# A change to a kernel

A Trainium2 kernel in raw Bass. Each change is traced through the code before it is run; then its result is given, and at the end why.

## The inputs

From the reference program:

~~~python
kernel_name = 'mk_xattn_ffn_d4_seqx_r4_22c72f'
~~~

The reference program's inputs, by name, type and shape:

~~~text
x: float32 [8, 256, 256]
ctx_768: float32 [8, 256, 192]
mask_BxS2_bf1: bool [8, 256]
L0_xattn_Wq: float32 [256, 256]
L0_xattn_Wk: float32 [192, 256]
L0_xattn_Wv: float32 [192, 256]
L0_xattn_Wo: float32 [256, 256]
L0_ffn_Wr: float32 [256, 8]
L0_ffn_W1: float32 [8, 256, 1024]
L0_ffn_W2: float32 [8, 1024, 256]
L1_xattn_Wv: float32 [128, 256]
L1_xattn_bv: float32 [128]
L1_xattn_Wt: float32 [128, 192]
L1_xattn_bt: float32 [128]
L1_ffn_wqkv: float32 [2, 256, 1536]
L1_ffn_q_scale: float32 [2, 64]
L1_ffn_k_scale: float32 [2, 64]
L1_ffn_wo: float32 [2, 512, 256]
L1_ffn_ln_g: float32 [2, 256]
L1_ffn_ln_b: float32 [2, 256]
L1_ffn_w1: float32 [2, 256, 1364]
L1_ffn_b1: float32 [2, 1364]
L1_ffn_w2: float32 [2, 682, 256]
L1_ffn_b2: float32 [2, 256]
L2_xattn_Wq: float32 [256, 256]
L2_xattn_bq: float32 [256]
L2_xattn_Wk: float32 [192, 256]
L2_xattn_bk: float32 [256]
L2_xattn_Wv: float32 [192, 256]
L2_xattn_bv: float32 [256]
L2_xattn_Wo: float32 [256, 256]
L2_xattn_bo: float32 [256]
L2_xattn_scale: float32 [1]
L2_ffn_Wg: float32 [256, 8]
L2_ffn_W1: float32 [8, 256, 1024]
L2_ffn_b1: float32 [8, 1024]
L2_ffn_W2: float32 [8, 1024, 256]
L2_ffn_b2: float32 [8, 256]
L2_ffn_Ws1: float32 [256, 1024]
L2_ffn_bs1: float32 [1024]
L2_ffn_Ws2: float32 [1024, 256]
L2_ffn_bs2: float32 [256]
L3_xattn_Wq: float32 [256, 256]
L3_xattn_Wk: float32 [192, 256]
L3_xattn_Wv: float32 [192, 256]
L3_xattn_Wo: float32 [256, 256]
L3_xattn_bo: float32 [256]
L3_ffn_router_weight: float32 [16, 256]
L3_ffn_router_bias: float32 [16]
L3_ffn_w_gate: float32 [16, 128, 256]
L3_ffn_w_up: float32 [16, 128, 256]
L3_ffn_w_down: float32 [16, 256, 128]
~~~

## The kernel

This version passes the check below. Parts that the changes do not touch are left out, as marked.

~~~python
from contextlib import ExitStack
import numpy as np
import concourse.bass as bass
# ... lines 4 to 9 stand in the diff
AX_X = mybir.AxisListType.X
ds = bass.ds
P = 128
B, S, D = 8, 256, 256
T = B * S
NT = T // P
KD = D // P
DC = 192
KC = [P, DC - P]
GROUP = 512
NG = T // GROUP
TPG = GROUP // P
EPS = 1e-5
HUGE = 1e30
HEADS, HD, SLOT = 16, 16, 32
# ... lines 25 to 31 stand in the diff
E3, I3, NGRP3, TOPG3, TOPK3, SCALED3 = 16, 128, 4, 2, 4, 2.5
HSIM = 128
DEPTH, LH, LD, WIN = 2, 8, 64, 128
INNER = LH * LD
HID = int(D * 4 * 2 / 3)
HC_FF = -(-HID // P)
HPAD = HC_FF * P
QK_SCALE = 8.0
# ... lines 40 to 46 stand in the diff
        self.sem, self.base = sem, base
    def __call__(self, n):
        return self.sem, self.base + n
    def spent(self, n):
        self.base += n
class Steps:
    def __init__(self, count, i=0, per=0):
        self.count, self.at, self.n = count, i * per, 0
    def mark(self, ins):
        self.n += 1
        return ins.then_inc(self.count.sem, 1)
    def settle(self, eng):
        eng.wait_ge(*self.count(self.at + self.n))
    def link(self, eng, ins):
        self.mark(ins)
        self.settle(eng)
class Core:
    def __init__(self, nc, ctx, dram):
        self.nc, self.ctx, self.dram, self.counts, self.tensors = nc, ctx, dram, {}, 0
# ... lines 66 to 72 left out
        self.ident = self.sb("ident", [P, P])
        self.ones = self.sb("ones", [P, P])
        self.half = self.sb("pow_half", [P, 2, P])
        self.ps = ctx.enter_context(nc.psum_tensor("ps", [P, 8, 512], F32))
    def sb(self, name, shape, dt=F32, ctx=None):
        self.tensors += 1
        return (ctx or self.ctx).enter_context(self.nc.sbuf_tensor(f"{name}_{self.tensors}", shape, dt))
    def sig(self, name):
        return self.counts[name]
def load_phase(c):
    nc, loaded, set_up = c.nc, c.sig("loaded"), c.sig("set_up")
    with nc.Block() as block:
        @block.vector
        def _(dve):
            for name in SIGNALS:
                if name != "set_up":
                    dve.sem_inc(c.sig(name).sem, 1)
        @block.sync
        def _(sp):
            for name, dst in (("x", c.x), ("ctxT", c.ctxT), ("ident", c.ident)):
                sp.dma_start(dst[:], c.dram[name]).then_inc(loaded.sem, 16)
            sp.wait_ge(*loaded(48))
        @block.gpsimd
        def _(pool):
            nc.gpsimd.memset(c.ones[:], 1.0).then_inc(set_up.sem, 1)
            nc.gpsimd.memset(c.half[:, 0], 0.5).then_inc(set_up.sem, 1)
            nc.gpsimd.memset(c.half[:, 1], -0.5).then_inc(set_up.sem, 1)
            pool.sem_inc(set_up.sem, 1)
            pool.wait_ge(*set_up(3))
    loaded.spent(48)
    set_up.spent(3)
def store_phase(c):
    nc, stored = c.nc, c.sig("stored")
    with nc.Block() as block:
        @block.sync
        def _(sp):
            sp.dma_start(c.dram["out"], c.x[:]).then_inc(stored.sem, 16)
            sp.wait_ge(*stored(16))
    stored.spent(16)
def norm_phase(c, pieces, keep=False, transposed=True, affine=None):
# ... lines 113 to 117 left out
    with ctx:
# ... lines 119 to 125 left out
        def _(dve):
# ... lines 127 to 140 left out
            nc.vector.tensor_scalar(var[:], total[:], 1.0 / D, EPS, ALU.mult, ALU.add).then_inc(variance.sem, 1)
# ... lines 142 to 164 left out
        if transposed:
# ... lines 166 to 176 left out
            def _(act):
                with act.Fori(0, NT // 2) as i:
                    for s in range(2):
                        cols = ds((2 * i + s) * P, P)
                        act.wait_ge(*turned(2 * i + s + 1))
                        if affine is None:
                            ins = nc.scalar.copy(c.xT[:, :, cols], c.ps[:, s, 0:D].rearrange("p (k t) -> p k t", k=KD))
                        else:
                            for k in range(KD):
                                ins = nc.scalar.activation(c.xT[:, k, cols], c.ps[:, s, k * P:(k + 1) * P],
                                                           ACT.Identity, scale=affine[:, 0, k:k + 1],
                                                           bias=affine[:, 1, k:k + 1])
                        ins.then_inc(put.sem, 1)
    stepped.spent(count[0])
    for sgn, n in ((variance, 1), (powered, 1), (normed, NT)):
        sgn.spent(n)
    if transposed:
        turned.spent(NT)
        put.spent(NT)
    if keep:
# ... lines 197 to 221 stand in the diff
        if masked:
# ... lines 223 to 258 stand in the diff
                    w = slice(ch * P, (ch + 1) * P)
                    for kk in range(KD):
                        nc.tensor.matmul(bank[:, 0:S], wq[:, kk, w], c.xT[:, kk, cols_of],
                                         start=(kk == 0), stop=(kk == KD - 1))
                    for kk, rows_k in enumerate(KC):
                        ins = nc.tensor.matmul(bank[:, S:2 * S], wk[0:rows_k, kk, w], ctxk[0:rows_k, kk, cols_of],
                                               start=(kk == 0), stop=(kk == 1 and not masked))
                    if masked:
                        ins = nc.tensor.matmul(bank[:, S:2 * S], rowsel[:], mbias[:, cols_of], start=False, stop=True)
                    ins.then_inc(qk_proj.sem, 1)
                pe.wait_ge(*staged(i + 1))
                for kt in range(2):
                    bank = c.ps[:, 6 + kt]
                    if biased:
                        nc.tensor.matmul(bank[:, 0:D], c.ones[0:1, :], rows[:, 0], start=True, stop=False)
                    for kk, rows_k in enumerate(KC):
                        ins = nc.tensor.matmul(bank[:, 0:D], cst[0:rows_k, kk, kt * P:(kt + 1) * P], wv[0:rows_k, kk],
                                               start=(kk == 0 and not biased), stop=(kk == 1))
# ... lines 277 to 294 stand in the diff
                    if ch < 2:
                        pe.wait_ge(*qk_put(CHUNKS * i + CHUNKS))
                    else:
# ... lines 298 to 373 stand in the diff
            step.n = 1
            dve.wait_ge(*mstep(1))
            dve.wait_ge(*loaded(16 * n_loads))
            if masked:
                step.link(dve, nc.vector.tensor_copy(mask[:], mask8[:]))
                step.mark(nc.vector.tensor_tensor(ctxk[:, 0], c.ctxT[:, 0], mask[:], ALU.mult))
                step.mark(nc.vector.tensor_tensor(ctxk[0:KC[1], 1], c.ctxT[0:KC[1], 1], mask[0:KC[1]], ALU.mult))
                step.link(dve, nc.vector.tensor_reduce(anyk[:], mask[:].rearrange("p (b s) -> p b s", b=B), AX_X,
                                                       ALU.max))
                step.link(dve, nc.vector.tensor_scalar(mbias[:], mask[0:1], -1.0, HUGE, ALU.add, ALU.mult))
# ... lines 384 to 397 stand in the diff
                                          c.ps[:, 6 + kt, 0:D].rearrange("p (h d) -> p h d", h=HEADS)
# ... lines 399 to 432 stand in the diff
    other, own = v.unsqueeze(2).to_broadcast(shape), v.unsqueeze(3).to_broadcast(shape)
    step.mark(nc.vector.tensor_tensor(gt, other, own, ALU.is_gt))
    step.link(dve, nc.vector.tensor_tensor(eq, other, own, ALU.is_equal))
    step.link(dve, nc.vector.tensor_tensor(eq, eq, tri.unsqueeze(1).to_broadcast(shape), ALU.mult))
    step.link(dve, nc.vector.tensor_tensor(gt, gt, eq, ALU.add))
    step.link(dve, nc.vector.tensor_reduce(rank, gt, AX_X, ALU.add))
def logits_on_pe(c, pe, wr, lgT, n, made, copied, lg_bank=2):
    nc = c.nc
    for g in range(NG):
        if g >= 2:
            pe.wait_ge(*copied(g - 1))
# ... lines 444 to 449 left out
        ins = nc.tensor.transpose(c.ps[:, lg_bank, t * n:(t + 1) * n], lgT[0:n, t * P:(t + 1) * P],
                                  c.ident[0:n, 0:n])
    ins.then_inc(made.sem, 1)
def softmax_router(c, tag, cw, top, passed=None):
    nc, ctx = c.nc, ExitStack()
    loaded, made, copied, step_s = c.sig("weights_in"), c.sig("logits"), c.sig("logitsT_put"), c.sig("dve_step")
    shifted, exped, chosen, counted = c.sig("shifted"), c.sig("exped"), c.sig("chosen"), c.sig("counted")
    with ctx:
        def sb(name, shape):
            return c.sb("ro_" + name, shape, F32, ctx)
# ... lines 460 to 464 left out
        before, run = sb("before", [P, 2, NT, E]), sb("run", [P, NT, E])
# ... lines 466 to 469 left out
        def _(sp):
            sp.dma_start(wr[:], c.dram[tag + "wr"]).then_inc(loaded.sem, 16)
            sp.dma_start(tri[:], c.dram["tri8"].partition_broadcast(P)).then_inc(loaded.sem, 16)
            sp.dma_start(upto[:], c.dram["upto"]).then_inc(loaded.sem, 16)
# ... lines 474 to 484 left out
        def _(act):
            for g in range(NG):
                act.wait_ge(*made(g + 1))
                nc.scalar.copy(lgT[0:E, g * GROUP:(g + 1) * GROUP], c.ps[0:E, g % 2, :]).then_inc(copied.sem, 1)
            act.wait_ge(*shifted(1))
            nc.scalar.activation(pr[:].rearrange("p t e -> p (t e)"), v[:].rearrange("p t e -> p (t e)"),
                                 ACT.Exp).then_inc(exped.sem, 1)
        @block.vector
        def _(dve):
# ... lines 494 to 500 left out
            dve.wait_ge(*exped(1))
# ... lines 502 to 546 left out
def expert_phases(c, tag):
    nc, ctx, first = c.nc, ExitStack(), tag == "L0f_"
    n_exp = E if first else E + 1
    loads = 2 if first else 4
    w_in, h_done, h_put = [c.sig("even_expert_in"), c.sig("odd_expert_in")], c.sig("h_done"), c.sig("h_put")
    y_done, y_added, used, passing = c.sig("y_done"), c.sig("y_added"), c.sig("expert_used"), c.sig("dve_step")
    with ctx:
# ... lines 554 to 569 left out
        def _(sp):
            def load(e, par):
                parts = [(w1[:, par], "w1"), (w2[:, par], "w2")]
                parts += [] if first else [(b1[:, par], "b1"), (b2[:, par], "b2")]
                for dst, name in parts:
                    sp.dma_start(dst, c.dram[tag + name][ds(e, 1)].squeeze(0)).then_inc(w_in[par].sem, 16)
# ... lines 576 to 585 left out
        def _(pe):
            def expert(e, par, pair):
                with pe.Fori(0, NG) as g:
                    n = e * NG + g
                    pe.wait_ge(*w_in[par](pair * 16 * loads + 16 * loads))
# ... lines 591 to 601 left out
                    pe.wait_ge(*y_added(TPG * n))
                    for tt in range(TPG):
# ... lines 604 to 609 left out
                        ins.then_inc(y_done.sem, 1)
                pe.wait_ge(*y_added(TPG * NG * (e + 1)))
# ... lines 612 to 614 left out
        def _(act):
            def expert(e, par, pair):
                with act.Fori(0, NG) as g:
                    n = e * NG + g
                    for f in range(FC):
                        if not first and f == 0:
                            act.wait_ge(*w_in[par](pair * 16 * loads + 16 * loads))
                        act.wait_ge(*h_done(FC * n + f + 1))
                        nc.scalar.activation(h[:, f], c.ps[:, f % 2, :], ACT.Relu if first else ACT.Silu,
                                             bias=0.0 if first else b1[:, par, f:f + 1]).then_inc(h_put.sem, 1)
            experts(act, expert)
        @block.vector
        def _(dve):
            if first:
                with dve.Fori(0, NT) as t:
                    xt = c.x[:, ds(t, 1)].squeeze(1)
                    nc.vector.scalar_tensor_tensor(xt, c.xn[:, ds(t, 1)].squeeze(1), passed[:, ds(t, 1)], xt, ALU.mult,
                                                   ALU.add).then_inc(passing.sem, 1)
                dve.wait_ge(*passing(NT))
            def expert(e, par, pair):
                with dve.Fori(0, NG) as g:
                    n = e * NG + g
                    dve.wait_ge(*y_added(TPG * n))
                    for tt in range(TPG):
                        dve.wait_ge(*y_done(TPG * n + tt + 1))
                        xt = c.x[:, ds(g * TPG + tt, 1)].squeeze(1)
                        weight = cw[:].rearrange("p t e -> p (t e)")[:, ds((g * TPG + tt) * n_exp + e, 1)]
                        nc.vector.scalar_tensor_tensor(xt, c.ps[:, 2 + tt, 0:D], weight, xt, ALU.mult, ALU.add
                                                       ).then_inc(y_added.sem, 1)
# ... lines 644 to 653 left out
def grouped_router(c, cw):
    nc, ctx = c.nc, ExitStack()
    loaded, made, copied, step_s = c.sig("weights_in"), c.sig("logits"), c.sig("logitsT_put"), c.sig("dve_step")
    scored = c.sig("exped")
    n, per = E3, E3 // NGRP3
    with ctx:
        def sb(name, shape):
            return c.sb("gr_" + name, shape, F32, ctx)
        wr, lgT = sb("wr", [P, KD, n]), sb("lgT", [P, T])
        tri4, tri16, bias = sb("tri4", [P, per, per]), sb("tri16", [P, n, n]), sb("bias", [P, 1, n])
# ... lines 664 to 669 left out
        def _(sp):
            sp.dma_start(wr[:], c.dram["L3f_wr"]).then_inc(loaded.sem, 16)
            sp.dma_start(tri4[:], c.dram["tri4"].partition_broadcast(P)).then_inc(loaded.sem, 16)
# ... lines 673 to 731 left out
def grouped_experts(c):
# ... lines 733 to 735 left out
    y_done, y_added = c.sig("y_done"), c.sig("y_added")
    WE = 2 * KD * I3 + D
    with ctx:
# ... lines 739 to 789 left out
        def _(dve):
            with dve.Fori(0, E3 // 2) as i:
                for par in range(2):
# ... lines 793 to 798 left out
                    def add(g):
# ... lines 800 to 812 left out
    for sgn in w_in:
# ... lines 814 to 819 left out
def similarity_phase(c):
    nc, ctx = c.nc, ExitStack()
    loaded, staged, projected, put = c.sig("weights_in"), c.sig("ctx_staged"), c.sig("qk_proj"), c.sig("qk_put")
    squared, summed, rooted = c.sig("squared"), c.sig("sq_summed"), c.sig("rooted")
    dotted, added, step_s = c.sig("y_done"), c.sig("y_added"), c.sig("dve_step")
    with ctx:
        def sb(name, shape):
            return c.sb("si_" + name, shape, F32, ctx)
# ... lines 828 to 838 left out
        def _(pe):
            pe.wait_ge(*loaded(32))
            with pe.Fori(0, H) as i:
                for s in range(2):
                    bank = c.ps[:, s, :]
                    pe.wait_ge(*squared(2 * i))
                    cols = ds((2 * i + s) * S, S)
# ... lines 846 to 868 left out
        def _(act):
            act.wait_ge(*loaded(32))
            with act.Fori(0, H) as i:
                for s in range(2):
                    act.wait_ge(*projected(2 * i + s + 1))
                    for side in range(2):
                        part = c.ps[:, s, side * S:(side + 1) * S]
                        nc.scalar.activation(vt[:, s, side], part, ACT.Identity, bias=b[:, side:side + 1])
                        ins = nc.scalar.activation(sq[:, s, side * S:(side + 1) * S], part, ACT.Square,
                                                   bias=b[:, side:side + 1])
# ... lines 879 to 896 left out
    for sgn in (projected, squared, summed, rooted, dotted, added):
        sgn.spent(B)
def local_attention(c, d, z):
    nc, ctx, dram = c.nc, ExitStack(), c.dram
# ... lines 901 to 906 left out
     o_put, y_done, added, pool_s, pair_s) = (c.sig(n) for n in names)
    HC = INNER // P
    HALF = LD // 2
    with ctx:
        def sb(name, shape):
            return c.sb("la_" + name, shape, F32, ctx)
        wqkv, wo = sb("wqkv", [P, KD, 3 * INNER]), sb("wo", [P, HC, D])
# ... lines 914 to 922 left out
        pr, pT = sb("p", [P, 2, 3 * WIN]), sb("pT", [P, 2, 3 * WIN])
        mx, nm, rs = sb("mx", [P, LH, 2]), sb("nm", [P, LH, 2]), sb("rs", [P, LH, 2])
        rec, on, ot = sb("rec", [P, LH, 2]), sb("on", [P, 2, INNER]), sb("ot", [P, 2, HC, P])
# ... lines 926 to 935 left out
        def rotate(engine, eng, step, tt, side):
            a = t1[:, tt, side].rearrange("p (h d) -> p h d", h=LH)
            b = t2[:, tt, side].rearrange("p (h d) -> p h d", h=LH)
            for lo, hi in ((0, HALF), (HALF, LD)):
                src = a[:, :, HALF - lo:HALF - lo + HALF]
# ... lines 941 to 963 left out
        def _(pe):
            pe.wait_ge(*loaded(80))
            pe.wait_ge(*pair_s(SETUP - 1))
            with pe.Fori(0, B) as i:
# ... lines 968 to 985 left out
                for tt in range(2):
                    pe.wait_ge(*q_rot(2 * i + tt + 1))
                    pe.wait_ge(*k_rot(2 * i + tt + 1))
                    for side in range(2):
                        bank = c.ps[:, ((7, 0), (1, 2))[tt][side], :]
# ... lines 991 to 994 left out
                def score(h):
# ... lines 996 to 998 left out
                    bank = c.ps[:, 3 + h % 2, :]
# ... lines 1000 to 1012 left out
                def weigh(h):
                    pe.wait_ge(*p_put(LH * i + h + 1))
                    cols = slice(h * LD, (h + 1) * LD)
                    nc.tensor.matmul(c.ps[:, 5, cols], pT[:, h % 2, 0:P], v[:, 0, cols], start=True, stop=True)
                    for kt in range(2):
                        ins = nc.tensor.matmul(c.ps[:, 6, cols], pT[:, h % 2, (1 + kt) * P:(2 + kt) * P],
                                               v[:, kt, cols], start=(kt == 0), stop=(kt == 1))
                    ins.then_inc(weighed.sem, 1)
# ... lines 1021 to 1044 left out
        def _(act):
            with act.Fori(0, B) as i:
# ... lines 1047 to 1060 left out
                for h in range(LH + 1):
                    if h < LH:
# ... lines 1063 to 1065 left out
                        for n, (lo, hi) in enumerate(SPLIT):
                            ins = nc.scalar.activation(pr[:, h % 2, lo:hi], c.ps[:, 3 + h % 2, lo:hi], ACT.Exp,
                                                       bias=nm[:, h, n:n + 1], accum_out=rs[:, h, n:n + 1])
# ... lines 1069 to 1079 left out
        def _(dve):
# ... lines 1081 to 1094 left out
            with dve.Fori(0, B) as i:
                step = Steps(step_s, i, 5)
                for tt in range(2):
                    dve.wait_ge(*squared(2 * i + tt + 1))
                    nc.vector.tensor_reduce(ss[:, tt], sq[:, tt].rearrange("p (h d) -> p h d", d=LD), AX_X, ALU.add
                                            ).then_inc(summed.sem, 1)
                for tt in range(2):
# ... lines 1102 to 1104 left out
                    nc.vector.tensor_tensor(
                        t1[:, tt].rearrange("p a (h d) -> p (a h) d", d=LD),
                        c.ps[:, 1 + 3 * tt:3 + 3 * tt, :].rearrange("p a (h d) -> p (a h) d", d=LD),
                        rn[:, tt].unsqueeze(2).to_broadcast([P, 2 * LH, LD]), ALU.mult).then_inc(lengthed.sem, 1)
                for tt in range(2):
                    dve.wait_ge(*lengthed(2 * i + tt + 1))
# ... lines 1111 to 1113 left out
                for h in range(LH):
                    dve.wait_ge(*scored(LH * i + h + 1))
                    for n, (lo, hi) in enumerate(SPLIT):
                        ins = nc.vector.tensor_reduce(mx[:, h, n:n + 1], c.ps[:, 3 + h % 2, lo:hi], AX_X, ALU.max)
                    ins.then_inc(topped.sem, 1)
                    dve.wait_ge(*topped(LH * i + h + 1))
                    nc.vector.tensor_scalar(nm[:, h], mx[:, h], -1.0, None, ALU.mult).then_inc(negated.sem, 1)
                dve.wait_ge(*exped(LH * i + LH))
                step.link(dve, nc.vector.reciprocal(rec[:], rs[:]))
                dve.wait_ge(*weighed(LH * i + LH))
                for qt in range(2):
                    nc.vector.tensor_tensor(on[:, qt].rearrange("p (h d) -> p h d", h=LH),
                                            c.ps[:, 5 + qt, :].rearrange("p (h d) -> p h d", h=LH),
                                            rec[:, :, qt].unsqueeze(2).to_broadcast([P, LH, LD]), ALU.mult
                                            ).then_inc(o_normed.sem, 1)
                for qt in range(2):
                    dve.wait_ge(*y_done(2 * i + qt + 1))
                    zt = z[:, ds(2 * i + qt, 1)].squeeze(1)
                    nc.vector.tensor_tensor(zt, zt, c.ps[:, 1 + qt, 0:D], ALU.add).then_inc(added.sem, 1)
# ... lines 1133 to 1136 left out
    for sgn, n in ((z_staged, 1), (h_turned, 1), (h_put, 1), (qkv_done, 2), (squared, 2), (v_put, 2), (summed, 2),
                   (rooted, 2), (lengthed, 2), (q_rot, 2), (k_rot, 2), (qk_turned, 4), (qk_put, 4), (scored, LH),
                   (topped, LH), (negated, LH), (exped, LH), (p_turned, LH), (p_put, LH), (weighed, LH),
                   (o_normed, 2), (o_turned, 2), (o_put, 2), (y_done, 2), (added, 2)):
        sgn.spent(B * n)
def local_ff(c, d, z, last):
    nc, ctx, dram = c.nc, ExitStack(), c.dram
    loaded, moved, zeroed = c.sig("weights_in"), c.sig("shifted_in"), c.sig("pool_step")
    h_done, gated, h_put = c.sig("h_done"), c.sig("gated"), c.sig("h_put")
    y_done, added, ended = c.sig("y_done"), c.sig("y_added"), c.sig("dve_step")
    with ctx:
        def sb(name, shape):
            return c.sb("lf_" + name, shape, F32, ctx)
# ... lines 1150 to 1152 left out
        with nc.Block(no_gpsimd_drain=True) as block:
# ... lines 1154 to 1158 left out
            def _(sp):
# ... lines 1160 to 1164 left out
                for dst, name in ((w1, "w1"), (w2, "w2"), (b1, "b1"), (b2, "b2"), (affine, "affine")):
                    sp.dma_start(dst[:], dram["L1f_" + name][d]).then_inc(loaded.sem, 16)
# ... lines 1167 to 1177 left out
        def _(pe):
            with pe.Fori(0, NG) as g:
# ... lines 1180 to 1190 left out
                for tt in range(TPG):
# ... lines 1192 to 1195 left out
                    ins.then_inc(y_done.sem, 1)
        @block.scalar
        def _(act):
            with act.Fori(0, NG) as g:
                for f in range(NH):
                    act.wait_ge(*h_done(NH * g + f + 1))
                    nc.scalar.activation(gs[:, f % 2], c.ps[:, 2 * (f % 2) + 1, :], ACT.Gelu,
                                         bias=b1[:, 1, f:f + 1]).then_inc(gated.sem, 1)
        @block.vector
        def _(dve):
            with dve.Fori(0, NG) as g:
                for f in range(NH):
                    dve.wait_ge(*gated(NH * g + f + 1))
                    nc.vector.scalar_tensor_tensor(h[:, f], c.ps[:, 2 * (f % 2), :], b1[:, 0, f:f + 1],
                                                   gs[:, f % 2], ALU.add, ALU.mult).then_inc(h_put.sem, 1)
                for tt in range(TPG):
                    dve.wait_ge(*y_done(TPG * g + tt + 1))
                    zt = z[:, ds(g * TPG + tt, 1)].squeeze(1)
                    nc.vector.tensor_tensor(zt, zt, c.ps[:, 4 + tt, 0:D], ALU.add).then_inc(added.sem, 1)
            if last:
                dve.wait_ge(*added(NT))
                nc.vector.tensor_tensor(c.x[:], c.x[:], z[:], ALU.add).then_inc(ended.sem, 1)
# ... lines 1218 to 1229 left out
def _more_layouts(a, o):
    f4 = np.float32
# ... lines 1232 to 1266 left out
def _rope():
    f4 = np.float32
# ... lines 1269 to 1272 left out
    scale = base[None] ** ((t - S // 2) / f4(WIN // 2))[:, None]
# ... lines 1274 to 1297 left out
def _chunked(a, rows=P):
    n = -(-a.shape[0] // rows)
    out = np.zeros((n * rows,) + a.shape[1:], a.dtype)
    out[:a.shape[0]] = a
    return out.reshape((n, rows) + a.shape[1:]).swapaxes(0, 1)
def _padded_heads(w):
    out = np.zeros(w.shape[:-1] + (HEADS, SLOT), w.dtype)
    out[..., 0:HD] = w.reshape(w.shape[:-1] + (HEADS, HD))
    return out.reshape(w.shape[:-1] + (HEADS * SLOT,))
def _layouts(inp):
    f4 = np.float32
    a = {k: np.asarray(v) for k, v in inp.items()}
    o = {}
    o["x"] = a["x"].reshape(NT, P, D).swapaxes(0, 1)
    o["ctxT"] = _chunked(a["ctx_768"].reshape(T, DC).T)
    o["mask"] = a["mask_BxS2_bf1"].reshape(1, T).view(np.uint8)
    o["ident"] = np.eye(P, dtype=f4)
    z = np.zeros(D, f4)
    for tag, src, bq, bk, bv, bo in (("L0x_", "L0_xattn_", z, z, z, z),
                                     ("L2x_", "L2_xattn_", a["L2_xattn_bq"], a["L2_xattn_bk"], a["L2_xattn_bv"],
                                      a["L2_xattn_bo"]),
                                     ("L3x_", "L3_xattn_", z, z, z, a["L3_xattn_bo"])):
# ... lines 1320 to 1326 stand in the diff
        kb[:, MAX_ROW] = -1.0
        o[tag + "cols"] = np.stack([qb.reshape(CHUNKS, P).T, kb.reshape(CHUNKS, P).T], 1)
        if tag != "L0x_":
# ... lines 1330 to 1336 stand in the diff
def kernel(**inputs):
    import concourse.bacc as _bacc
    from concourse import mybir as _mybir
    from concourse.bass_utils import run_bass_kernel_spmd as _run
    nc = _bacc.Bacc("TRN2", target_bir_lowering=False, num_devices=1)
    arrays, dram = {}, {}
    for name, a in _layouts(inputs).items():
        arrays[f"in_{name}_dram"] = a
        dram[name] = nc.dram_tensor(f"in_{name}_dram", a.shape, _mybir.dt.from_np(a.dtype), kind="ExternalInput").ap()
    out = nc.dram_tensor("out_0_dram", (B, S, D), _mybir.dt.float32, kind="ExternalOutput").ap()
    dram["out"] = out.rearrange("b (t p) d -> p (b t) d", p=P)
    _program(nc, dram, STAGES)
    r = _run(nc, [arrays], core_ids=[0])
    return r.results[0]["out_0_dram"]
~~~

## The check

Each version is built for the chip and then run in the instruction-level simulator with its race detector on. The run must end, and the outputs must be finite and agree with the reference within bounds. A version can fail by a data race, a semaphore race, a deadlock, NaN or inf, wrong values, a read of memory that it has not written, or a refusal by the build. The simulator fills memory that was never written with NaN and refuses most reads of bytes that still belong to an earlier tile.

## Change 1, to the kernel above

~~~diff
--- before.py
+++ after.py
@@ -4,6 +4,7 @@
 from concourse import mybir
 F32 = mybir.dt.float32
 BF16 = mybir.dt.bfloat16
+F32R = mybir.dt.float32r
 U8 = mybir.dt.uint8
 ALU = mybir.AluOpType
 ACT = mybir.ActivationFunctionType
@@ -25,7 +26,6 @@
 CHUNKS = HEADS * SLOT // P
 HPC = P // SLOT
 MASK_ROW, MAX_ROW = HD, HD + 1
-VW = HD + 1
 E, FF = 8, 1024
 FC = FF // P
 CAP = int(1.25 * T / E)
@@ -40,7 +40,8 @@
 SIGNALS = """dve_step dve_pair pool_step variance powered normed turned xT_put kept mask_step ctx_staged qk_proj
 qk_put v_proj v_put scored max_put max_turned q_topped scored_T exped weighed summed o_normed o_turned o_put y_done
 y_added logits logitsT_put shifted chosen counted h_done h_put gated expert_used squared sq_summed rooted z_staged
-h_turned qkv_done lengthed q_rotated k_rotated qk_turned max_negated p_turned p_put inverted set_up""".split()
+h_turned qkv_done lengthed q_rotated k_rotated qk_turned max_negated p_turned p_put inverted set_up
+q_split k_lead_put k_rest_put spread""".split()
 DMA_SIGNALS = "loaded weights_in even_expert_in odd_expert_in shifted_in stored".split()
 class Signal:
     def __init__(self, sem, base):
@@ -197,25 +198,29 @@
         kept.spent(NT)
 def xattn_phase(c, tag, masked=False, scale=0.25, biased=False, scale_in=False):
     nc, ctx, dram = c.nc, ExitStack(), c.dram
-    names = ("weights_in", "mask_step", "ctx_staged", "qk_proj", "qk_put", "v_proj", "v_put", "scored", "max_put",
-             "max_turned", "q_topped", "scored_T", "exped", "weighed", "summed", "o_normed", "o_turned", "o_put",
-             "y_done", "y_added")
-    (loaded, mstep, staged, qk_proj, qk_put, v_proj, v_put, scored, max_put, max_turned, topped, scored_T, exped,
-     weighed, inverted, o_normed, o_turned, o_put, y_done, y_added) = (c.sig(n) for n in names)
+    names = ("weights_in", "mask_step", "ctx_staged", "qk_proj", "qk_put", "v_proj", "v_put", "q_split", "k_lead_put",
+             "k_rest_put", "scored", "max_put", "max_turned", "q_topped", "scored_T", "exped", "weighed", "o_put",
+             "summed", "inverted", "spread", "o_normed", "y_done", "y_added")
+    (loaded, mstep, staged, qk_proj, qk_put, v_proj, v_put, q_split, k_lead, k_rest, scored, max_put, max_turned,
+     topped, scored_T, exped, weighed, o_put, summed, inverted, spread, o_normed, y_done, y_added) = (
+        c.sig(n) for n in names)
     PAIRS = HEADS // 2
     with ctx:
         def sb(name, shape, dt=F32):
             return c.sb("xa_" + name, shape, dt, ctx)
         wq, wk = sb("wq", [P, KD, HEADS * SLOT]), sb("wk", [P, 2, HEADS * SLOT])
-        wv, wo = sb("wv", [P, 2, D]), sb("wo", [P, KD, D])
+        wv, wo = sb("wv", [P, 2, D]), sb("wo", [P, CHUNKS, D])
         cols = sb("cols", [P, 2, CHUNKS])
+        pick, give = sb("pick", [P, CHUNKS, HEADS]), sb("give", [P, CHUNKS, P])
         rows = sb("rows", [1, 2, D]) if biased else None
-        q, k = sb("q", [P, CHUNKS, S]), sb("k", [P, CHUNKS, S])
+        qk = sb("qk", [P, 2, 2, S])
+        qh, ql = sb("qh", [P, CHUNKS, S], F32R), sb("ql", [P, CHUNKS, S], F32R)
+        kh, kl = sb("kh", [P, HEADS, S], F32R), sb("kl", [P, HEADS, S], F32R)
         cst = sb("ctx", [P, 2, S])
-        va = sb("v", [P, 2, HEADS, VW])
-        mx = sb("mx", [P, 2, CHUNKS, HPC, SLOT])
-        pt = sb("pT", [P, 2, 2, 2, S])
-        rec, on, ot = sb("rec", [P, 2, HEADS]), sb("on", [P, 2, D]), sb("ot", [P, 2, KD, P])
+        va = sb("v", [P, 2, HEADS, SLOT])
+        mx = sb("mx", [P, 2, CHUNKS, HPC, SLOT], F32R)
+        pt = sb("pT", [P, 2, HPC, 2, S])
+        ot, rec = sb("ot", [P, CHUNKS, S]), sb("rec", [P, S])
         qscale = sb("qscale", [P, 1]) if scale_in else None
         qcols = sb("qcols", [P, CHUNKS]) if scale_in else None
         ctxk = c.ctxT
@@ -223,36 +228,53 @@
             mask8, mask = sb("mask8", [P, T], U8), sb("mask", [P, T])
             anyk, mbias, ctxk = sb("anyk", [P, B]), sb("mbias", [1, T]), sb("ctxk", [P, 2, T])
             rowsel = sb("rowsel", [1, P])
-        n_loads = 5 + biased + scale_in + 2 * masked
+        n_loads = 7 + biased + scale_in + 2 * masked
         block = ctx.enter_context(nc.Block(no_gpsimd_drain=True))
-        MSTEPS = 8
+        MSTEPS = 7 if masked else 2 if scale_in else 1
         @block.sync
         def _(sp):
-            loads = [(wq, "wq"), (wk, "wk"), (wv, "wv"), (wo, "wo"), (cols, "cols")]
-            loads += [(rows, "rows")] if biased else []
+            loads = [(wq, tag + "wq"), (wk, tag + "wk"), (wv, tag + "wv"), (wo, tag + "wo"), (cols, tag + "cols"),
+                     (pick, "pick"), (give, "give")]
+            loads += [(rows, tag + "rows")] if biased else []
             loads += [(rowsel, "rowsel")] if masked else []
             for dst, name in loads:
-                sp.dma_start(dst[:], dram[tag + name]).then_inc(loaded.sem, 16)
+                sp.dma_start(dst[:], dram[name]).then_inc(loaded.sem, 16)
             if scale_in:
                 sp.dma_start(qscale[:], dram[tag + "scale"].partition_broadcast(P)).then_inc(loaded.sem, 16)
             if masked:
                 sp.dma_start(mask8[:], dram["mask"].partition_broadcast(P)).then_inc(loaded.sem, 16)
         @block.gpsimd
         def _(pool):
+            nc.gpsimd.memset(kh[:], 0.0)
+            nc.gpsimd.memset(kl[:], 0.0)
+            nc.gpsimd.memset(rec[:], 0.0)
             nc.gpsimd.memset(mx[:], 0.0)
             nc.gpsimd.memset(va[:], 1.0).then_inc(mstep.sem, 1)
+            pool.wait_ge(*mstep(1))
             with pool.Fori(0, B) as i:
                 pool.wait_ge(*v_proj(2 * i))
                 nc.gpsimd.tensor_copy(cst[:], c.ctxT[:, :, ds(i * S, S)]).then_inc(staged.sem, 1)
+                for ch in range(CHUNKS):
+                    b = ch % 2
+                    pool.wait_ge(*qk_put(CHUNKS * i + ch + 1))
+                    nc.gpsimd.tensor_copy(qh[:, ch], qk[:, b, 0]).then_inc(q_split.sem, 1)
+                    for j in range(HPC):
+                        r = slice(j * SLOT, (j + 1) * SLOT)
+                        ins = nc.gpsimd.tensor_copy(kh[r, ch * HPC + j], qk[r, b, 1])
+                    ins.then_inc(k_lead.sem, 1)
+                    pool.wait_ge(*q_split(2 * (CHUNKS * i + ch) + 1))
+                    nc.gpsimd.tensor_tensor(ql[:, ch], qk[:, b, 0], qh[:, ch].bitcast(F32), ALU.subtract
+                                            ).then_inc(q_split.sem, 1)
+            pool.wait_ge(*q_split(2 * CHUNKS * B))
         @block.tensor
         def _(pe):
             pe.wait_ge(*loaded(16 * n_loads))
-            pe.wait_ge(*mstep(MSTEPS if masked or scale_in else 2))
+            pe.wait_ge(*mstep(MSTEPS))
             with pe.Fori(0, B) as i:
                 cols_of = ds(i * S, S)
                 for ch in range(CHUNKS):
                     if ch < 2:
-                        pe.wait_ge(*o_put(2 * i))
+                        pe.wait_ge(*o_normed(2 * i))
                     else:
                         pe.wait_ge(*qk_put(CHUNKS * i + ch - 1))
                     bank = c.ps[:, 4 + ch % 2]
@@ -277,18 +299,19 @@
                     ins.then_inc(v_proj.sem, 1)
                 pe.wait_ge(*y_added(2 * i))
                 for p in range(PAIRS):
+                    ch = p // 2
                     if p % 2 == 0:
-                        pe.wait_ge(*qk_put(CHUNKS * i + p // 2 + 1))
+                        pe.wait_ge(*q_split(2 * (CHUNKS * i + ch) + 1))
+                        pe.wait_ge(*k_lead(CHUNKS * i + ch + 1))
                     if p < 2:
                         pe.wait_ge(*exped(PAIRS * i))
                     else:
                         pe.wait_ge(*max_put(PAIRS * i + p - 1))
-                    for qt in range(2):
-                        for j in range(2):
-                            r = SLOT * (2 * (p % 2) + j)
+                    for j in range(2):
+                        for qt in range(2):
                             ins = nc.tensor.matmul(c.ps[:, 2 * (p % 2) + j, qt * S:(qt + 1) * S],
-                                                   q[r:r + SLOT, p // 2, qt * P:(qt + 1) * P],
-                                                   k[r:r + SLOT, p // 2, :], start=True, stop=True)
+                                                   qh[:, ch, qt * P:(qt + 1) * P], kh[:, 2 * p + j, :],
+                                                   start=True, stop=True)
                     ins.then_inc(scored.sem, 1)
                 for ch in range(CHUNKS):
                     pe.wait_ge(*max_put(PAIRS * i + 2 * ch + 2))
@@ -298,76 +321,91 @@
                         pe.wait_ge(*topped(CHUNKS * i + ch - 1))
                     for qt in range(2):
                         ins = nc.tensor.transpose(c.ps[:, 4 + ch % 2, qt * P:(qt + 1) * P],
-                                                  mx[:, qt, ch].rearrange("p h s -> p (h s)"), c.ident[:])
+                                                  mx[:, qt, ch].rearrange("p h s -> p (h s)").bitcast(F32),
+                                                  c.ident[:])
                     ins.then_inc(max_turned.sem, 1)
                 def score_T(p):
-                    pe.wait_ge(*topped(CHUNKS * i + p // 2 + 1))
+                    ch = p // 2
+                    pe.wait_ge(*topped(CHUNKS * i + ch + 1))
+                    pe.wait_ge(*k_rest(CHUNKS * i + ch + 1))
                     if p < 2:
                         pe.wait_ge(*max_put(PAIRS * i + PAIRS))
                     else:
                         pe.wait_ge(*exped(PAIRS * i + p - 1))
+                    for j in range(2):
+                        for kt in range(2):
+                            out = c.ps[:, 2 * (p % 2) + j, kt * S:(kt + 1) * S]
+                            keys = slice(kt * P, (kt + 1) * P)
+                            nc.tensor.matmul(out, kh[:, 2 * p + j, keys], qh[:, ch, :], start=True, stop=False)
+                            nc.tensor.matmul(out, kh[:, 2 * p + j, keys], ql[:, ch, :], start=False, stop=False)
+                            ins = nc.tensor.matmul(out, kl[:, 2 * p + j, keys], qh[:, ch, :], start=False, stop=True)
+                    ins.then_inc(scored_T.sem, 1)
+                def weigh(ch):
+                    pe.wait_ge(*exped(PAIRS * i + 2 * ch + 2))
+                    if ch == 0:
+                        pe.wait_ge(*v_put(2 * i + 2))
                     for kt in range(2):
-                        for j in range(2):
-                            r = SLOT * (2 * (p % 2) + j)
-                            ins = nc.tensor.matmul(c.ps[:, 2 * (p % 2) + j, kt * S:(kt + 1) * S],
-                                                   k[r:r + SLOT, p // 2, kt * P:(kt + 1) * P],
-                                                   q[r:r + SLOT, p // 2, :], start=True, stop=True)
-                    ins.then_inc(scored_T.sem, 1)
-                def weigh(p):
-                    pe.wait_ge(*exped(PAIRS * i + p + 1))
-                    if p == 0:
-                        pe.wait_ge(*v_put(2 * i + 2))
-                    for j in range(2):
-                        h = 2 * p + j
-                        for qt in range(2):
-                            for kt in range(2):
-                                ins = nc.tensor.matmul(c.ps[:, 6 + qt, h * VW:(h + 1) * VW],
-                                                       pt[:, p % 2, j, kt, qt * P:(qt + 1) * P],
-                                                       va[:, kt, h], start=(kt == 0), stop=(kt == 1))
+                        for j in range(HPC):
+                            ins = nc.tensor.matmul(
+                                c.ps[j * SLOT:(j + 1) * SLOT, 6 + ch // 2, (ch % 2) * S:(ch % 2 + 1) * S],
+                                va[:, kt, ch * HPC + j], pt[:, ch % 2, j, kt], start=(kt == 0), stop=(kt == 1),
+                                tile_position=(0, j * SLOT))
                     ins.then_inc(weighed.sem, 1)
-                score_T(0)
-                for p in range(PAIRS):
-                    if p + 1 < PAIRS:
-                        score_T(p + 1)
-                    weigh(p)
+                for ch in range(CHUNKS):
+                    score_T(2 * ch)
+                    score_T(2 * ch + 1)
+                    if ch >= 1:
+                        weigh(ch - 1)
+                weigh(CHUNKS - 1)
+                pe.wait_ge(*o_put(2 * i + 2))
+                for ch in range(CHUNKS):
+                    ins = nc.tensor.matmul(c.ps[0:HEADS, 4, 0:S], pick[:, ch], ot[:, ch], start=(ch == 0),
+                                           stop=(ch == CHUNKS - 1))
+                ins.then_inc(summed.sem, 1)
+                pe.wait_ge(*inverted(i + 1))
+                for ch in range(CHUNKS):
+                    ins = nc.tensor.matmul(c.ps[:, 5 - ch // 2, (ch % 2) * S:(ch % 2 + 1) * S], give[:, ch], rec[:],
+                                           start=True, stop=True)
+                    if ch % 2:
+                        ins.then_inc(spread.sem, 1)
+                pe.wait_ge(*o_normed(2 * i + 2))
                 for qt in range(2):
-                    pe.wait_ge(*o_normed(2 * i + qt + 1))
-                    for kk in range(KD):
-                        ins = nc.tensor.transpose(c.ps[:, 4 + qt, kk * P:(kk + 1) * P],
-                                                  on[:, qt, kk * P:(kk + 1) * P], c.ident[:])
-                    ins.then_inc(o_turned.sem, 1)
-                for qt in range(2):
-                    pe.wait_ge(*o_put(2 * i + qt + 1))
                     if biased:
                         nc.tensor.matmul(c.ps[:, qt, 0:D], c.ones[0:1, :], rows[:, 1], start=True, stop=False)
-                    for kk in range(KD):
-                        ins = nc.tensor.matmul(c.ps[:, qt, 0:D], ot[:, qt, kk], wo[:, kk],
-                                               start=(kk == 0 and not biased), stop=(kk == KD - 1))
+                    for ch in range(CHUNKS):
+                        ins = nc.tensor.matmul(c.ps[:, qt, 0:D], ot[:, ch, qt * P:(qt + 1) * P], wo[:, ch],
+                                               start=(ch == 0 and not biased), stop=(ch == CHUNKS - 1))
                     ins.then_inc(y_done.sem, 1)
         @block.scalar
         def _(act):
             act.wait_ge(*loaded(16 * n_loads))
-            if scale_in:
-                act.wait_ge(*mstep(MSTEPS))
+            act.wait_ge(*mstep(MSTEPS))
             with act.Fori(0, B) as i:
                 for ch in range(CHUNKS):
                     act.wait_ge(*qk_proj(CHUNKS * i + ch + 1))
-                    nc.scalar.activation(q[:, ch], c.ps[:, 4 + ch % 2, 0:S], ACT.Identity,
+                    if ch >= 2:
+                        act.wait_ge(*q_split(2 * (CHUNKS * i + ch) - 2))
+                        act.wait_ge(*k_rest(CHUNKS * i + ch - 1))
+                    else:
+                        act.wait_ge(*q_split(2 * CHUNKS * i))
+                        act.wait_ge(*k_rest(CHUNKS * i))
+                    nc.scalar.activation(qk[:, ch % 2, 0], c.ps[:, 4 + ch % 2, 0:S], ACT.Identity,
                                          bias=qcols[:, ch:ch + 1] if scale_in else cols[:, 0, ch:ch + 1],
                                          scale=qscale[:, 0:1] if scale_in else scale)
-                    nc.scalar.activation(k[:, ch], c.ps[:, 4 + ch % 2, S:2 * S], ACT.Identity,
+                    nc.scalar.activation(qk[:, ch % 2, 1], c.ps[:, 4 + ch % 2, S:2 * S], ACT.Identity,
                                          bias=cols[:, 1, ch:ch + 1]).then_inc(qk_put.sem, 1)
                 for p in range(PAIRS):
                     act.wait_ge(*scored_T(PAIRS * i + p + 1))
-                    if p >= 2:
-                        act.wait_ge(*weighed(PAIRS * i + p - 1))
+                    if p >= 4:
+                        act.wait_ge(*weighed(CHUNKS * i + p // 2 - 1))
                     b0 = 2 * (p % 2)
-                    nc.scalar.activation(pt[:, p % 2].rearrange("p j k s -> p (j k s)"),
+                    nc.scalar.activation(pt[:, p // 2 % 2, b0:b0 + 2].rearrange("p j k s -> p (j k s)"),
                                          c.ps[:, b0:b0 + 2].rearrange("p j n -> p (j n)"),
                                          ACT.Exp).then_inc(exped.sem, 1)
-                for qt in range(2):
-                    act.wait_ge(*o_turned(2 * i + qt + 1))
-                    nc.scalar.copy(ot[:, qt].rearrange("p k t -> p (k t)"), c.ps[:, 4 + qt, 0:D]).then_inc(o_put.sem, 1)
+                for n in range(2):
+                    act.wait_ge(*weighed(CHUNKS * i + 2 * n + 2))
+                    nc.scalar.copy(ot[:, 2 * n:2 * n + 2].rearrange("p c s -> p (c s)"), c.ps[:, 6 + n]
+                                   ).then_inc(o_put.sem, 1)
         @block.vector
         def _(dve):
             step = Steps(mstep)
@@ -384,14 +422,19 @@
                 step.link(dve, nc.vector.tensor_tensor(
                     mbias[:].rearrange("p (b s) -> p b s", b=B), mbias[:].rearrange("p (b s) -> p b s", b=B),
                     anyk[0:1].unsqueeze(2).to_broadcast([1, B, S]), ALU.mult))
-                step.link(dve, nc.vector.memset(rec[:], 0.0))
             elif scale_in:
-                for _ in range(MSTEPS - 2):
-                    step.link(dve, nc.vector.tensor_scalar(qcols[:], cols[:, 0], qscale[:, 0:1], None, ALU.mult))
-                step.link(dve, nc.vector.memset(rec[:], 0.0))
-            else:
-                step.link(dve, nc.vector.memset(rec[:], 0.0))
+                step.link(dve, nc.vector.tensor_scalar(qcols[:], cols[:, 0], qscale[:, 0:1], None, ALU.mult))
+            assert step.n == MSTEPS
             with dve.Fori(0, B) as i:
+                def rest(ch):
+                    dve.wait_ge(*k_lead(CHUNKS * i + ch + 1))
+                    for j in range(HPC):
+                        r = slice(j * SLOT, (j + 1) * SLOT)
+                        ins = nc.vector.tensor_tensor(kl[r, ch * HPC + j], qk[r, ch % 2, 1],
+                                                      kh[r, ch * HPC + j].bitcast(F32), ALU.subtract)
+                    ins.then_inc(k_rest.sem, 1)
+                for ch in range(CHUNKS):
+                    rest(ch)
                 for kt in range(2):
                     dve.wait_ge(*v_proj(2 * i + kt + 1))
                     nc.vector.tensor_copy(va[:, kt, :, 0:HD],
@@ -399,34 +442,30 @@
                                           ).then_inc(v_put.sem, 1)
                 for p in range(PAIRS):
                     dve.wait_ge(*scored(PAIRS * i + p + 1))
-                    b0, h0 = 2 * (p % 2), 2 * (p % 2)
-                    nc.vector.tensor_reduce(mx[:, :, p // 2, h0:h0 + 2, MAX_ROW].rearrange("p t h -> p h t"),
+                    b0 = 2 * (p % 2)
+                    nc.vector.tensor_reduce(mx[:, :, p // 2, b0:b0 + 2, MAX_ROW].rearrange("p t h -> p h t"),
                                             c.ps[:, b0:b0 + 2].rearrange("p j (t n) -> p j t n", t=2), AX_X,
                                             ALU.max).then_inc(max_put.sem, 1)
                 for ch in range(CHUNKS):
                     dve.wait_ge(*max_turned(CHUNKS * i + ch + 1))
-                    nc.vector.tensor_tensor(q[:, ch], q[:, ch], c.ps[:, 4 + ch % 2, 0:S], ALU.add
+                    nc.vector.tensor_tensor(qh[:, ch], qh[:, ch].bitcast(F32), c.ps[:, 4 + ch % 2, 0:S], ALU.add
                                             ).then_inc(topped.sem, 1)
-                dve.wait_ge(*weighed(PAIRS * i + PAIRS))
-                for qt in range(2):
-                    o = c.ps[:, 6 + qt, 0:HEADS * VW].rearrange("p (h v) -> p h v", h=HEADS)
-                    nc.vector.reciprocal(rec[:, qt], o[:, :, HD]).then_inc(inverted.sem, 1)
-                for qt in range(2):
-                    o = c.ps[:, 6 + qt, 0:HEADS * VW].rearrange("p (h v) -> p h v", h=HEADS)
-                    dve.wait_ge(*inverted(2 * i + qt + 1))
-                    nc.vector.tensor_tensor(on[:, qt].rearrange("p (h d) -> p h d", h=HEADS), o[:, :, 0:HD],
-                                            rec[:, qt].unsqueeze(2).to_broadcast([P, HEADS, HD]), ALU.mult
-                                            ).then_inc(o_normed.sem, 1)
+                dve.wait_ge(*summed(i + 1))
+                nc.vector.reciprocal(rec[0:HEADS], c.ps[0:HEADS, 4, 0:S]).then_inc(inverted.sem, 1)
+                for n in range(2):
+                    dve.wait_ge(*spread(2 * i + n + 1))
+                    o = ot[:, 2 * n:2 * n + 2].rearrange("p c s -> p (c s)")
+                    nc.vector.tensor_tensor(o, o, c.ps[:, 5 - n], ALU.mult).then_inc(o_normed.sem, 1)
                 for qt in range(2):
                     dve.wait_ge(*y_done(2 * i + qt + 1))
                     xt = c.x[:, ds(2 * i + qt, 1)].squeeze(1)
                     nc.vector.tensor_tensor(xt, xt, c.ps[:, qt, 0:D], ALU.add).then_inc(y_added.sem, 1)
     loaded.spent(16 * n_loads)
-    mstep.spent(MSTEPS if masked or scale_in else 2)
-    for sgn, n in ((staged, 1), (qk_proj, CHUNKS), (qk_put, CHUNKS), (v_proj, 2), (v_put, 2), (scored, PAIRS),
-                   (max_put, PAIRS), (max_turned, CHUNKS), (topped, CHUNKS), (scored_T, PAIRS), (exped, PAIRS),
-                   (weighed, PAIRS), (inverted, 2), (o_normed, 2), (o_turned, 2), (o_put, 2), (y_done, 2),
-                   (y_added, 2)):
+    mstep.spent(MSTEPS)
+    for sgn, n in ((staged, 1), (qk_proj, CHUNKS), (qk_put, CHUNKS), (v_proj, 2), (v_put, 2),
+                   (q_split, 2 * CHUNKS), (k_lead, CHUNKS), (k_rest, CHUNKS), (scored, PAIRS), (max_put, PAIRS),
+                   (max_turned, CHUNKS), (topped, CHUNKS), (scored_T, PAIRS), (exped, PAIRS), (weighed, CHUNKS),
+                   (o_put, 2), (summed, 1), (inverted, 1), (spread, 2), (o_normed, 2), (y_done, 2), (y_added, 2)):
         sgn.spent(B * n)
 def rank_rule(nc, dve, step, v, gt, eq, tri, rank):
     shape = [P, v.shape[1], v.shape[2], v.shape[2]]
@@ -1320,7 +1359,7 @@
         o[tag + "wq"] = _chunked(_padded_heads(a[src + "Wq"]))
         o[tag + "wk"] = _chunked(_padded_heads(a[src + "Wk"]))
         o[tag + "wv"] = _chunked(a[src + "Wv"])
-        o[tag + "wo"] = _chunked(a[src + "Wo"])
+        o[tag + "wo"] = _chunked(np.ascontiguousarray(_padded_heads(a[src + "Wo"].T).T))
         qb = _padded_heads(bq).reshape(HEADS, SLOT).copy()
         kb = _padded_heads(bk).reshape(HEADS, SLOT).copy()
         qb[:, MASK_ROW] = 1.0 if tag == "L0x_" else 0.0
@@ -1330,7 +1369,12 @@
             o[tag + "rows"] = np.stack([bv, bo])[None]
     sel = np.zeros((1, HPC, SLOT), f4)
     sel[:, :, MASK_ROW] = 1.0
-    o["L0x_rowsel"] = sel.reshape(1, P)
+    o["rowsel"] = sel.reshape(1, P)
+    pick, give = np.zeros((HPC, SLOT, CHUNKS, HEADS), f4), np.zeros((P, CHUNKS, HPC, SLOT), f4)
+    for h in range(HEADS):
+        pick[h % HPC, HD, h // HPC, h] = 1.0
+        give[h, h // HPC, h % HPC] = 1.0
+    o["pick"], o["give"] = pick.reshape(P, CHUNKS, HEADS), give.reshape(P, CHUNKS, P)
     o["L2x_scale"] = a["L2_xattn_scale"].reshape(1, 1)
     _more_layouts(a, o)
     return {k: np.ascontiguousarray(v) for k, v in o.items()}
~~~

### Trace

**Step 1. Inventory, in diff order.**
- Header: adds `F32R`, drops `VW`.
- `SIGNALS`: adds `q_split`, `k_lead_put`, `k_rest_put`, `spread`.
- Names: `inverted` gets its own signal; `o_turned` is gone.
- Buffers: `wo` becomes [P,4,D]. New are `pick`, `give`, `qk` (two slots), `qh/ql` [P,4,S] and `kh/kl` [P,16,S]; `ot` and `rec` are new-shaped. `va` is 32 wide, and `pt` holds two chunks.
- Loads: 7 + options. MSTEPS: 7/2/1.
- Pool: memsets, then the per-chunk split of q and k.
- PE: first projection waits on `o_normed`; scores use `qh`,`kh`; `score_T` has three products; `weigh` goes per chunk with column tiles in banks 6/7; `pick` uses bank 4 and `give` banks 5/4.
- ACT: fills `qk`, does exp per pair, copies banks 6/7 to `ot`.
- DVE: `rest`, `topped` on `qh`, reciprocal, multiply.
- Spent totals; layouts of `wo`, `rowsel`, `pick`, `give`.

**Step 2. Setup counts.** CHUNKS = 512/128 = 4 and PAIRS = 8. Masked: `step.n = 1`, then copy (2), two marks (3, 4), reduce (5), mbias (6), last multiply (7), which equals MSTEPS. With `scale_in` the count is 2; otherwise 1. The assertion holds. Loads number seven base entries plus the options, matching `n_loads`.

**Step 3. Space for the masked case.** Bytes per partition: weights, columns and pick/give 16,672 (without `rows`); `qk`, `qh`, `ql` 12,288; `kh`, `kl` 32,768; `cst`, `va`, `mx` 10,240; `pt` 16,384; `ot`, `rec` 5,120; mask buffers 35,360. That is about 128.8 KB, or 130.9 KB with `rows`. Four possible 16 KiB globals add 65.5 KB, still under about 213 KB. Some global allocations are left out, so the total is not exact, but nothing printed points to an overflow.

**Step 4. Is the `qk` slot reused too early?** At i=0, ch=2, ACT waits `q_split(2)` and `k_rest(1)`: both q operations and the k remainder of chunk 0. At i=1, ch=0 it waits `q_split(8)` and `k_rest(4)`. At i=7, ch=3 it waits `q_split(60)` and `k_rest(30)`, which is chunk index 29 finished. The reader of each half is covered.

**Step 5. Can the new waits deadlock?** Pool stages `cst` before waiting on `qk_put(1)`. PE projects ch 0 and 1; ACT fills the slots; Pool raises `q_split` and `k_lead`; DVE starts with `rest(0)`. ACT then passes ch=2 and PE's ch=3 wait `qk_put(2)` is met. V projection waits only for `staged(1)`. In the tail, `o_put(2)` follows `weighed(2)` and `weighed(4)`, then `summed`, `inverted`, `spread`, `o_normed`, `y_done`. No cycle appears.

**Step 6. PSUM.** Scores use banks 0/1 and 2/3 alternately, and `score_T(p)` waits for `exped(p-1)`, so its pair has been read. In `weigh`, the four `j` tiles write separate quadrants; kt=0 starts and kt=1 adds. Chunks 0 and 1 share bank 6 in different columns, and chunk 0 is complete before chunk 1 starts. The Trainium skill's "PSUM" page says a starting matmul clears bits, not data, so chunk 0 survives. `pick` writes bank 4 after all `topped` waits. `give` fills bank 5, then bank 4 after `inverted`; DVE reads bank 5 after the first `spread` and bank 4 after the second. The next projection waits `o_normed(2i)`. These banks are ordered.

**Step 7. `ot` and `pt`.** ACT at p=4 waits `weighed(4i+1)`, chunk 0, before reusing slot 0. PE reads `ot` for `pick`; DVE overwrites it only after `summed` and `spread`; PE reads again after `o_normed(2i+2)`. ACT's next write follows later PE work through `weighed`. Both buffers close.

**Step 8. Operands and values.** `kl[r]`, `qk[r]` and `kh[r]` all start in the same quadrant. `va[:, kt, h]` has 32 columns for a 32-partition output at `tile_position=(0, j*SLOT)`. Row HD of each slot holds the sum of exponentials; `pick` selects it, and `give` spreads the inverse to the slot. Padded `wo` rows are zero. `rec` rows 16 to 127 are zeroed. The maximum enters `qh` as one value per query, so its rounding shifts all keys equally. The Trainium skill does not say what float32r engine writes require; the producers here write declared F32R tensors.

**Step 9. Who orders the `ql` write before its read?** Pool writes `ql[:, ch]` with `q_split` reaching 2n+2, where n = 4i+ch. The reader in `score_T` waits
`pe.wait_ge(*topped(CHUNKS * i + ch + 1))` and `pe.wait_ge(*k_rest(CHUNKS * i + ch + 1))`. Neither is `q_split`. An indirect route must be sought.
PE waits for scores were `q_split(2n+1)`. At i=0 these are 1, 3, 5, 7. Value 3 implies chunk 0's `ql` is finished, 5 implies chunk 1's, 7 implies chunk 2's. All eight scores precede every `score_T`, so `ql[:,0..2]` are ordered.
Chunk 3 needs 8. PE's largest wait in this trip is 7. `k_lead(4)` is raised by the k copies, which Pool issues before the chunk 3 subtraction. `k_rest(4)` follows only `k_lead(4)`. `topped(4)` follows `max_turned(4)`, which follows `max_put(8)`, `scored(8)` and `q_split(7)`. None includes increment 8.
ACT waits for `q_split(8)` only at the start of i=1, after the exps that need `score_T(6)` and `score_T(7)`. Pool's own final wait comes after the loop. So PE's matmul on `ql[:, 3, :]` is unordered with Pool's write. At the last trip the same gap is 64 needed against 63 waited.

**Step 10. Does the same gap touch `qh`?** Pool's subtraction reads `qh[:, ch].bitcast(F32)`. DVE writes `qh[:, ch]` in `topped` after `max_turned(4i+ch+1)`. For chunks 0 to 2, the later score waits order it. For chunk 3, that chain again contains only `q_split(8i+7)`, so DVE's in-place add and Pool's read are also unordered. The `q_split(2n+1)` wait orders Pool's lead copy, not this read.

**Step 11. Could the long path settle it?** The subtraction probably ends early in time, since scores, maxima and transposes lie between, but elapsed time is no ordering. All xattn engine lines between projection and `y_added` are printed, so no unseen wait exists there.

**Step 12. Weighing.** Setup, banks, slots and counts close. Steps 9 and 10 leave two unordered pairs on chunk 3 in every trip. The first met is Pool's read of `qh[:, 3]` against DVE's `topped` write, then PE's read of `ql[:, 3]`. A race detector is expected to report them, while values would likely be right. The forecast is a data race.

Verdict before the run: it fails with a data race (chance of passing: 12 in 100).

### Result

The version was refused by the build.

~~~text
AssertionError: memset: ap has dtype dt.float32r, which MEMSET cannot write (the compiler back end fails NEFF generation with NCC_IXCG864, an ISA check); memset a float32 bitcast of the access pattern instead, ap.bitcast(dt.float32), which fills it with the constant's float32 bits (a float32r matmul truncates the low 12 mantissa bits of whatever the tile holds)
  line 1335, in _program: layers[n]()
  line 1325, in <lambda>: lambda: (norm_phase(c, [(c.x, 0)]), xattn_phase(c, "L0x_", masked=True)),
  line 246, in xattn_phase: @block.gpsimd
  line 248, in _: nc.gpsimd.memset(kh[:], 0.0)
~~~

## Trying a fix

The build stops at line 248, `nc.gpsimd.memset(kh[:], 0.0)`: MEMSET cannot write `dt.float32r`, and change 1 declares `kh` as F32R. Its `kl` memset has the same slip, and its F32R `mx` turns the old `mx` memset into another. `rec` and `va` stay F32. Each of the three fills needs a float32 view; zero has the same bits, so the tiles keep their type for the matmuls. Behind the refusal stand the two unordered pairs of steps 9 and 10: PE reaches only `q_split(8i+7)` before chunk 3's `topped` and `score_T`, while the subtraction raises 8i+8. One PE wait for `q_split(2n+2)`, with n = 4i+ch, before the transposes of `mx` orders both pairs, since `topped` follows `max_turned` and `score_T` follows on PE.

~~~diff
--- before.py
+++ after.py
@@ -246,8 +246,8 @@
         @block.gpsimd
         def _(pool):
-            nc.gpsimd.memset(kh[:], 0.0)
-            nc.gpsimd.memset(kl[:], 0.0)
+            nc.gpsimd.memset(kh[:].bitcast(F32), 0.0)
+            nc.gpsimd.memset(kl[:].bitcast(F32), 0.0)
             nc.gpsimd.memset(rec[:], 0.0)
-            nc.gpsimd.memset(mx[:], 0.0)
+            nc.gpsimd.memset(mx[:].bitcast(F32), 0.0)
             nc.gpsimd.memset(va[:], 1.0).then_inc(mstep.sem, 1)
             pool.wait_ge(*mstep(1))
@@ -316,4 +316,5 @@
                 for ch in range(CHUNKS):
                     pe.wait_ge(*max_put(PAIRS * i + 2 * ch + 2))
+                    pe.wait_ge(*q_split(2 * (CHUNKS * i + ch) + 2))
                     if ch < 2:
                         pe.wait_ge(*qk_put(CHUNKS * i + CHUNKS))
~~~

All three F32R fills now write a float32 view, and the new wait orders Pool's last subtraction before the `qh` and `ql` uses that follow. It cannot deadlock: `q_split(8i+8)` needs only `qk_put(4i+4)` and Pool's own steps. No count or space changes. The remaining risk is another build rule for float32r operands or for the column tiles, which the first refusal would have hidden, and the bounds on the values. A pass is more likely than not. Chance of passing: 72 in 100.

The patched version failed with a data race.

~~~text
RaceCondition: Serialization hazard (Pool instruction with Q7 core 2 reading SBUF partitions 32-47 then Pool instruction with Q7 core 0 reading SBUF partitions 32-47): the earlier instruction is Pool instruction #16 and engine Pool is only synchronized with Pool instructions through #14 when the current instruction issues; two Q7 cores both reading, or both writing, the same 16 SBUF partitions at the same time can corrupt data and hang the Pool engine (seen on trn2 hardware). Make the Pool engine wait for the earlier instruction's completion before it issues the current one.
Earlier instruction:
I-330 :  PL TensorCopy wait:S[qk_put]>=R[Pool_tmp_327] out=[dt.float32r@xa_qh_25_set:[[1024, 128], [1, 256]]] in=[dt.float32@xa_qk_24_set:[[1024, 128], [1, 256]]]  update:S[q_split]++1
Current instruction:
[cut]
~~~

### A second try, on top of the first

The MEMSET refusal is gone; a fault that it hid shows. Pool instruction #16, I-330, copies `qk[:, b, 0]` to `qh[:, ch]` over 128 partitions from 0, so Q7 core 2 serves partitions 32-47. The current instruction is cut in the message. By the code it is the j = 1 copy of `qk[r, b, 1]` to `kh[r, ch * HPC + j]`: starting at 32, it gives them to core 0. Pool is synchronized only through #14, since change 1 puts its `q_split(2n+1)` wait, n = 4i+ch, behind the `kh` copies. The same slip turns round there: the subtraction spans all partitions again, unordered against those copies. A repair moves the wait ahead of the `kh` copies and adds a `k_lead(n+1)` wait before the subtraction. Among the four copies cores 0 and 1 keep disjoint partitions.

~~~diff
--- before.py
+++ after.py
@@ -259,9 +259,10 @@
                     pool.wait_ge(*qk_put(CHUNKS * i + ch + 1))
                     nc.gpsimd.tensor_copy(qh[:, ch], qk[:, b, 0]).then_inc(q_split.sem, 1)
+                    pool.wait_ge(*q_split(2 * (CHUNKS * i + ch) + 1))
                     for j in range(HPC):
                         r = slice(j * SLOT, (j + 1) * SLOT)
                         ins = nc.gpsimd.tensor_copy(kh[r, ch * HPC + j], qk[r, b, 1])
                     ins.then_inc(k_lead.sem, 1)
-                    pool.wait_ge(*q_split(2 * (CHUNKS * i + ch) + 1))
+                    pool.wait_ge(*k_lead(CHUNKS * i + ch + 1))
                     nc.gpsimd.tensor_tensor(ql[:, ch], qk[:, b, 0], qh[:, ch].bitcast(F32), ALU.subtract
                                             ).then_inc(q_split.sem, 1)
~~~

Each change between a full-width Pool instruction and the quadrant copies now has a completion wait. Across chunks and trips the subtraction meets only other full-width copies before the next `q_split` wait, so the core mapping agrees. Both waits count Pool's own earlier increments, so no deadlock or changed total arises. What remains is a fault that the early stop hid, for example in the column tiles of `weigh` or in the float32r values. Chance of passing: 75 in 100.

The patched version passed the check.

The run confirms both repairs together; the patched version was not run on a chip. It cures the fault for the check. The `q_split(2n+2)` wait for steps 9 and 10 had no run of its own, so its need is argued from the code, not proven. It also holds the transposes of `mx`, which do not need it; waits on DVE before `topped` and on PE in `score_T` would serve too.

## Why change 1 failed

The first rule comes from the builder's message: MEMSET needs an output dtype that it can write, whatever type later readers want. Before the change `mx` was float32, and `kh` and `kl` did not exist.

The second fault has its own rule. A Pool compute instruction counts its Q7 cores from its operand's start partition. Consecutive Pool instructions are not a barrier between cores, as the Trainium skill's "GPSIMD Engine Reference" page says. Where the start changes and the same partitions pass to another core, with both instructions reading or both writing them, Pool needs a wait or an explicit drain for the earlier instruction. Before the change the Pool block printed here held only full-width memsets and the copy to `cst`, all starting at partition 0, so each core kept its partitions.

On a chip. The build refuses this version, so no program exists and nothing reaches a chip.

The trace in hindsight. Step 8 went wrong: "the producers here write declared F32R tensors" took the declared dtype as enough, without asking of each producing instruction whether it may write it. The memsets of `kh`, `kl` and `mx` were never tested; step 1 had noted them only as "memsets". The code shows the pairing, but the rule itself needed knowledge of the builder.

The trace also missed the hazard inside Pool. Step 8 noted that `kl[r]`, `qk[r]` and `kh[r]` share a quadrant, which serves DVE's subtraction, but no step compared the start partitions of consecutive Pool instructions. Step 12 then found only chunk 3's pairs open.

The race of steps 9 and 10 follows from the printed waits: in the first trip PE waits for at most `q_split` 7, while the chunk 3 subtraction gives 8. No run reported it. The first stopped at the build, the second at the Pool hazard, and from the first try on PE had the wait that orders both pairs. Ranking that race first in step 12 ignored that the build comes before the race detector. Its "The first met" is wrong among the races too: by the code the Pool hazard stands in every chunk, so chunk 0 meets it before chunk 3's pairs are reached.

To carry over. When a change declares a tile float32r, list every instruction that writes it, initialising memsets included, and check that each may output that dtype; a memset through a float32r access pattern is refused, and a float32 bitcast of the pattern is accepted. Settle such build rules before ranking races. Then, for Pool instructions in a row whose operands start at different partitions, map partitions to Q7 cores and look for a wait wherever a partition changes core.
